# A change to a kernel

A Trainium2 kernel in raw Bass. Each change is traced through the code before it is run; then its result is given, and at the end why.

## The inputs

The reference program's inputs, by name, type and shape:

~~~text
L0_attn_x: float32 [1, 4096, 256]
L0_attn_Wq: float32 [256, 256]
L0_attn_bq: float32 [256]
L0_attn_Wk: float32 [256, 256]
L0_attn_bk: float32 [256]
L0_attn_Wv: float32 [256, 256]
L0_attn_bv: float32 [256]
L0_attn_Wo: float32 [256, 256]
L0_attn_bo: float32 [256]
L0_ffn_wqkv: float32 [2, 256, 1536]
L0_ffn_q_scale: float32 [2, 64]
L0_ffn_k_scale: float32 [2, 64]
L0_ffn_wo: float32 [2, 512, 256]
L0_ffn_ln_g: float32 [2, 256]
L0_ffn_ln_b: float32 [2, 256]
L0_ffn_w1: float32 [2, 256, 1364]
L0_ffn_b1: float32 [2, 1364]
L0_ffn_w2: float32 [2, 682, 256]
L0_ffn_b2: float32 [2, 256]
~~~

## The kernel

This version passes the check below. Parts that the changes do not touch are left out, as marked.

~~~python
from contextlib import ExitStack, contextmanager
import concourse.bass as bass
from concourse import mybir
F32 = mybir.dt.float32
BF16 = mybir.dt.bfloat16
F32R = mybir.dt.float32r
ALU = mybir.AluOpType
ACT = mybir.ActivationFunctionType
AX = mybir.AxisListType
P = 128
S = 4096
E = 256
NT = S // P
C = 512
# ... lines 15 to 19 left out
H, D = 16, 16
# ... lines 21 to 26 left out
ROWS = 64
# ... lines 28 to 50 left out
def layer_norm_and_project(nc, ctx0, X, x, w_qkv, b_cols, b_v, cos, sin, ident, k_parts, q_parts, v_aug, ones, nulls):
    with ExitStack() as ctx:
        def sb(name, shape, dt=F32):
            return ctx.enter_context(nc.sbuf_tensor(name, shape, dt))
# ... lines 55 to 58 left out
        id_sb = sb("pid", [P, P])
# ... lines 60 to 62 left out
        mv = sb("pmv", [P, NT, 2])
        ve = sb("pve", [P, NT])
        half = sb("phalf", [P, TPC])
        rstd = sb("prstd", [P, NT])
# ... lines 67 to 105 left out
        def _(sp):
            for c in range(NC):
                sp.dma_start(X[:, c * TPC:(c + 1) * TPC, :],
                             x[c * C:(c + 1) * C, :].rearrange("(a p) e -> p a e", p=P)).then_inc(x_in[c], 16)
                if c == 0:
                    for dst, src in ((w_sb[:, :, :], w_qkv), (bc_sb[:, :], b_cols), (bv_sb[:, :], b_v),
                                     (id_sb[:, :], ident), (cos_sb[:, :], cos), (sin_sb[:, :], sin)):
                        sp.dma_start(dst, src).then_inc(w_in, 16)
            def chunk(c):
                token, tile = (c * C, c * TPC) if isinstance(c, int) else (sp.snap(c * C), sp.snap(c * TPC))
                for g in range(NG):
                    sp.wait_ge(p2_done, c * NG + g + 1)
                    dst = (q_parts, k_parts)[g // 2]
                    r = g % 2
                    for t in range(NPART):
                        sp.dma_start(dst[8 * r:8 * r + 8, t, :, bass.ds(token, C)],
# ... lines 122 to 137 left out
        def _(pool):
# ... lines 139 to 142 left out
            for c in range(NC):
                pool.wait_ge(aggr_done, c * TPC + TPC)
                pool.tensor_scalar(ve[:, c * TPC:(c + 1) * TPC], mv[:, c * TPC:(c + 1) * TPC, 1], EPS, None, ALU.add).then_inc(pool_ve, 1)
                pool.wait_ge(pool_ve, c + 1)
                pool.tensor_tensor(rstd[:, c * TPC:(c + 1) * TPC], ve[:, c * TPC:(c + 1) * TPC], half[:, :], ALU.pow).then_inc(rstd_done, 1)
            def chunk(c):
                for g in range(NG):
# ... lines 150 to 152 left out
                    pool.tensor_tensor(rot[:, b, :], ta[:, b, :], tb[:, b, :], ALU.add).then_inc(rot_done, 1)
# ... lines 154 to 159 left out
        def _(act):
            def chunk(c):
                act.wait_ge(xn_done, c * TPC + TPC)
                upto(act, t_done, c)
                act.activation(xs[:, :, :], X[:, bass.ds(c * TPC, TPC), :], ACT.Copy).then_inc(xs_done, 1)
# ... lines 165 to 175 left out
        def _(pe):
            pe.wait_ge(w_in, 6 * 16)
            def chunk(c):
                pe.wait_ge(xs_done, c + 1)
                upto(pe, xT_done, c)
                for a in range(TPC):
                    for e in range(EC):
                        last = pe.transpose(ps_t[:, e, a * P:(a + 1) * P], xs[:, a, e * P:(e + 1) * P], id_sb[:, :])
# ... lines 184 to 202 left out
        def _(dve):
            dve.memset(v_sb[:, :, :, D:DV], 1.0).then_inc(ones_set, 1)
            for c in range(NC):
                dve.wait_ge(x_in[c], 16)
                for a in range(TPC):
                    if c > 0 and a == 0:
                        dve.wait_ge(aggr_done, c * TPC)
                    dve.bn_stats(stats[:, a, :], X[:, c * TPC + a, :]).then_inc(stat_done, 1)
# ... lines 211 to 213 left out
            dve.wait_ge(aggr_done, NT)
            for c in range(NC):
                dve.wait_ge(rstd_done, c + 1)
                for a in range(TPC):
                    t = c * TPC + a
                    dve.tensor_scalar(X[:, t, :], X[:, t, :], mv[:, t, 0:1], rstd[:, t:t + 1],
# ... lines 220 to 222 left out
            def chunk(c):
                for g in range(NG):
# ... lines 225 to 229 left out
                    dve.scalar_tensor_tensor(out=ta[:, b, :], in0=ps_p[:, b, 0, :], scalar=bc_sb[:, j:j + 1],
                                             in1=cos_sb[:, bass.ds(c * C, C)], op0=ALU.add, op1=ALU.mult
                                             ).then_inc(rope_done, 1)
                    dve.scalar_tensor_tensor(out=tb[:, b, :], in0=ps_p[:, b, 1, :], scalar=bc_sb[:, j + 2:j + 3],
                                             in1=sin_sb[:, bass.ds(c * C, C)], op0=ALU.add, op1=ALU.mult
# ... lines 235 to 237 left out
                for a in range(TPC):
                    dve.tensor_tensor(v_sb[:, a, :, 0:D], ps_v[:, a, :].rearrange("p (h d) -> p h d", d=D),
                                      bv_sb[:, :].rearrange("p (h d) -> p h d", d=D), ALU.add)
                    last = dve.tensor_tensor(v_sb[:, a, :, DV:VW], ps_v[:, a, :].rearrange("p (h d) -> p h d", d=D)[:, :, 0:VW - DV],
                                             bv_sb[:, :].rearrange("p (h d) -> p h d", d=D)[:, :, 0:VW - DV], ALU.add)
                last.then_inc(vsb_done, 1)
            repeat(dve, NC, chunk)
def pace(order):
# ... lines 246 to 248 left out
    for b, (g, j) in enumerate(order):
# ... lines 250 to 257 left out
    for b, (g, j) in enumerate(order):
# ... lines 259 to 274 left out
def global_attention(nc, k_parts, q_parts, v_aug, o_raw, ident, ones, nulls, identb, mask_k, mask_q):
    with ExitStack() as ctx:
        def sb(name, shape, dt=F32):
            return ctx.enter_context(nc.sbuf_tensor(name, shape, dt))
# ... lines 279 to 283 left out
        vst = [sb(f"vst{i}", [P, NT, GH * VW]) for i in range(2)]
# ... lines 285 to 298 left out
        const_in = sem("g_const_in")
# ... lines 300 to 321 left out
        for s, st in enumerate(plan):
# ... lines 323 to 339 left out
        for s in range(NSTEP):
            for hp, half in enumerate(cut(s)):
# ... lines 342 to 353 left out
        def _(sp):
            for dst, src in ((id_f, ident), (id_b, identb), (mk_sb, mask_k), (mq_sb, mask_q)):
                sp.dma_start(dst[:, :], src).then_inc(const_in, 16)
            for i in range(2):
                for x in range(2):
                    sp.dma_start(kst[i][ROWS * x + KQ:ROWS * x + KM, :, :].bitcast(F32),
                                 ones.rearrange("a (p n) -> a p n", p=PAIRS)).then_inc(const_in, 16)
                    sp.dma_start(kst[i][ROWS * x + KM:ROWS * x + ROWS, :, :].bitcast(F32),
                                 nulls[0:ROWS - KM, :].rearrange("a (p n) -> a p n", p=PAIRS)).then_inc(const_in, 16)
# ... lines 363 to 408 left out
        def _(pool):
            pool.memset(zero[:, :], 0.0).then_inc(zero_set, 1)
            pool.wait_ge(zero_set, 1)
            for b in range(NB):
# ... lines 413 to 416 left out
                pool.tensor_tensor(msplit[:, p, :, 0], negm[:, p, :], zero[:, :], ALU.add).then_inc(m1_done, 1)
# ... lines 418 to 421 left out
        def _(act):
# ... lines 423 to 427 left out
            for s, (b, g, j, i, _, _) in enumerate(plan):
                off = max(0, i - TPC * j) * P
                if s >= PR:
                    act.wait_ge(pv_done, 2 * (s - PR) + 2)
                for hp in range(2):
                    n = 2 * s + hp
                    act.wait_ge(scored, n + 1)
                    act.activation(probs[:, s % PR, 2 * hp:2 * hp + 2, off:C], slots[place["score", n] % SR][:, :, off:C],
# ... lines 436 to 440 left out
        def _(dve):
            dve.memset(ps_o[:, :], 0.0).then_inc(o_zero, 1)
            def do(unit):
                b = unit[1]
                g, j = order[b]
                if unit[0] == "max":
# ... lines 447 to 451 left out
                    dve.tensor_reduce(mp[b % 2][:, h:h + 2, cc:cc + 1], slots[place["max", n] % SR][:, :, 0:width], AX.X, ALU.max
                                      ).then_inc(max_read, 1)
                    if n + 1 == max_last[b]:
# ... lines 455 to 457 left out
                        dve.tensor_reduce(negm[:, b % 2, :], mp[b % 2][:, :, 0:j + 1], AX.X, ALU.max, negate=True
# ... lines 459 to 470 left out
        def _(pe):
            pe.wait_ge(const_in, 12 * 16)
# ... lines 473 to 475 left out
            def need_k(g, j):
                for jj in range(j + 1):
                    if (g, jj) not in seen_k:
                        seen_k.add((g, jj))
                        pe.wait_ge(k_in[g % 2][jj], 16 * 5 * (g // 2 + 1))
            def free(at):
                if at >= SR:
                    kind, n = filled[at - SR]
                    pe.wait_ge(max_read if kind == "max" else exp_done, n + 1)
            def do(unit):
                b = unit[1]
                g, j = order[b]
                if unit[0] == "max":
                    _, _, a, hp, cc = unit
                    n = max_at[unit]
                    at = place["max", n]
                    if b not in seen_q:
                        seen_q.add(b)
                        pe.wait_ge(q_in[q_slot(b)], 16 * 6 * q_use(b))
                    need_k(g, cc)
                    free(at)
                    width = P * (a + 1) if cc == j else C
                    for x in range(2):
                        rows = slice(ROWS * x, ROWS * x + ROWS)
                        last = pe.matmul(slots[at % SR][:, x, 0:width], qst[q_slot(b)][rows, hp, a * P:(a + 1) * P],
                                         kst[g % 2][rows, hp, cc * C:cc * C + width], start=True, stop=True)
                    if cc == j:
                        for x in range(2):
                            last = pe.matmul(slots[at % SR][:, x, a * P:width], id_b[:, :], mq_sb[:, :], start=False, stop=True,
# ... lines 505 to 515 left out
            def score(s, hp):
                b, g, j, i, _, _ = plan[s]
                off = max(0, i - TPC * j) * P
                at = place["score", 2 * s + hp]
# ... lines 520 to 522 left out
                free(at)
                for x in range(2):
                    rows = slice(ROWS * x, ROWS * x + ROWS)
                    last = pe.matmul(slots[at % SR][:, x, off:C], kst[g % 2][rows, hp, i * P:(i + 1) * P],
                                     qst[q_slot(b)][rows, hp, off:C], start=True, stop=True)
                if i >= TPC * j:
                    for x in range(2):
                        last = pe.matmul(slots[at % SR][:, x, off:off + P], id_b[:, :], mk_sb[:, :], start=False, stop=True,
                                         skip_group_check=True)
                last.then_inc(scored, 1)
            def weigh(s, half):
                b, g, j, i, _, _ = plan[s]
                off = max(0, i - TPC * j) * P
# ... lines 536 to 539 left out
                mid = (off + C) // 2
                lo, hi = ((off, mid), (mid, C))[half]
                for h in range(GH):
                    last = pe.matmul(ps_o[32 * h:32 * h + VW, lo:hi], vst[g % 2][:, i, h * VW:(h + 1) * VW],
                                     probs[:, s % PR, h, lo:hi], start=(i == 0 and half == 0), stop=(s == last_step[b]),
# ... lines 545 to 564 left out
def project_out(nc, y_rows, o_raw, w_o, b_o, bcast):
    with ExitStack() as ctx:
        def sb(name, shape, dt=F32):
            return ctx.enter_context(nc.sbuf_tensor(name, shape, dt))
# ... lines 569 to 575 left out
        Y = sb("oy", [P, NT, E])
        ps_d = ctx.enter_context(nc.psum_tensor("ops_d", [P, G, C], F32))
        ps_y = ctx.enter_context(nc.psum_tensor("ops_y", [P, TPC, 512], F32))
        const_in = sem("o_const_in")
# ... lines 580 to 588 left out
        def _(sp):
            sp.dma_start(wo_sb[:, :, :], w_o).then_inc(const_in, 16)
            sp.dma_start(bo_sb[:, :], b_o).then_inc(const_in, 16)
            sp.dma_start(sel[:, :], bcast).then_inc(const_in, 16)
# ... lines 593 to 600 left out
            sp.dma_start(y_rows[:, NT - TPC:NT, :], Y[:, NT - TPC:NT, :]).then_inc(y_stored, 16)
            sp.wait_ge(y_stored, 16 * NC)
        @block.tensor
        def _(pe):
            pe.wait_ge(const_in, 48)
# ... lines 606 to 608 left out
                for g in range(G):
                    pe.matmul(ps_d[:, g, :], sel[:, :], raw[:, g, :], start=True, stop=True).then_inc(den_done, 1)
                upto(pe, y_out, c * TPC)
                for a in range(TPC):
                    for g in range(G):
                        if a == 0:
                            pe.wait_ge(on_done, c * G + g + 1)
                        last = pe.matmul(ps_y[:, a, 0:E], on[:, g, a * P:(a + 1) * P], wo_sb[:, g, :],
                                         start=(g == 0), stop=(g == G - 1))
                    last.then_inc(y_done, 1)
            repeat(pe, NC, chunk)
        @block.vector
        def _(dve):
            dve.wait_ge(const_in, 48)
            def chunk(c):
                for g in range(G):
                    dve.wait_ge(den_done, c * G + g + 1)
                    dve.reciprocal(rec[:, g, :], ps_d[:, g, :]).then_inc(rec_done, 1)
                upto(dve, y_done, c * TPC)
                for g in range(G):
                    dve.wait_ge(rec_done, c * G + g + 1)
                    dve.tensor_tensor(on[:, g, :], raw[:, g, :], rec[:, g, :], ALU.mult).then_inc(on_done, 1)
                for a in range(TPC):
                    dve.wait_ge(y_done, c * TPC + a + 1)
                    dve.tensor_tensor(Y[:, bass.ds(c * TPC + a, 1), :].rearrange("p a e -> p (a e)"),
                                      ps_y[:, a, 0:E], bo_sb[:, :], ALU.add).then_inc(y_out, 1)
            repeat(dve, NC, chunk)
def product3(pe, out, a_hi, a_lo, b_hi, b_lo, start, stop):
# ... lines 637 to 643 stand in the diff
        sem = ctx.enter_context(semaphores(nc, f"a{layer}_"))
        def psum(name, shape):
            return ctx.enter_context(nc.psum_tensor(f"a{layer}_{name}", shape, F32))
        OC = INNER // P
        NI = NT // 2
        N2 = 2 * P
        RW, PR, VR = 6, 4, 10
        HQ = LD // 2
        wq_hi, wq_lo = (sb(f"wq{i}", [P, EC, 3 * INNER], F32R) for i in "hl")
        wo_hi, wo_lo = (sb(f"wo{i}", [P, OC, E], F32R) for i in "hl")
# ... lines 654 to 659 stand in the diff
        blocks = sb("blocks", [P, HQ])
        ones = sb("ones", [P, HQ])
        row1 = sb("row1", [P, P], F32R)
        tab = sb("tab", [P, 4, N2])
        hT_hi, hT_lo = (sb(f"hT{i}", [P, 2, EC, N2 + 1], F32R) for i in "hl")
        t = sb("t", [P, 2, 2, 2, N2])
        rot = sb("rot", [P, 4, 2, N2])
        sq = sb("sq", [P, 4, 2, N2])
        sse = sb("sse", [P, N2])
        ssc = sb("ssc", [P, 2, 4, 4])
        rn = sb("rn", [P, 2, 4, 4])
        rnx = sb("rnx", [P, 2 * 4, 4, HQ])
        QK = sb("QK", [P, 8, RW * P])
        V = sb("V", [P, VR, INNER])
        mx = sb("mx", [P, 2, 4, 2])
        msp = sb("msp", [P, 2, 2, 4, HQ], F32R)
        negm = sb("negm", [P, 2, RW * P], F32R)
        PT = sb("PT", [P, PR, 4, 2 * N2])
        rec = sb("rec", [P, 2, N2])
        on = sb("on", [P, OC, N2])
        oT_hi, oT_lo = (sb(f"oT{i}", [P, OC, N2], F32R) for i in "hl")
        stage = PT[:, 0:2, :, :].rearrange("p a b c -> p (a b c)")
        SU = psum("SU", [P, 4, 512])
        BP = [psum(f"BP{i}", [P, 2, N2]) for i in range(2)]
        B6 = psum("B6", [P, 512])
        B7 = psum("B7", [P, 512])
        const_in, wq_in, wo_in = sem("const_in"), sem("wq_in"), sem("wo_in")
        wh_done, wl_done, set_done, nsc_done = sem("wh_done"), sem("wl_done"), sem("set_done"), sem("nsc_done")
        half_set, clear_done = sem("half_set"), sem("clear_done")
        tab_in = sem("tab_in")
        (xt_done, hh_done, hl_done, p_done, sq_done, rope_done, rot_done, ss_done, sse_done, sst_done, ssc_done, rn_done, rnx_done,
         bc_done, nrm_done, v_done, vc_done, s1_done, max_done, mh_done, ml_done, mt_done, nm_done, s2_done, exp_done,
         av_done, rec_done, on_done, ohi_done, olo_done, wo_done, x2_done) = [sem(n) for n in (
             "xt", "hh", "hl", "p", "sq", "rope", "rot", "ss", "sse", "sst", "ssc", "rn", "rnx", "bc", "nrm", "v", "vc", "s1",
             "max", "mh", "ml", "mt", "nm", "s2", "exp", "av", "rec", "on", "ohi", "olo", "wo", "x2")]
        def live(k):
            return 0 <= k < NI
        def win(w):
            return 0 <= w < NT
        def last_pair(kb):
            return min((kb + 1) // 2, NI - 1)
        def spans(w, n):
            a = w % RW
            if a + n <= RW:
                return [(a * P, 0, n * P)]
            return [(a * P, 0, (RW - a) * P), (0, (RW - a) * P, (a + n - RW) * P)]
        block = ctx.enter_context(nc.Block())
# ... lines 707 to 713 stand in the diff
            sp.dma_start(stage[:, 0:OC * E], w_o).then_inc(wo_in, 16)
            for k in range(NI):
                if k >= 1:
                    sp.wait_ge(rope_done, 16 * k)
                sp.dma_start(tab[:, :, :], rope[:, k, :, :]).then_inc(tab_in, 16)
        @block.gpsimd
        def _(pool):
            pool.memset(half[:, :], -0.5).then_inc(half_set, 1)
            pool.memset(msp[:, :, :, :, :].rearrange("p a b c d -> p (a b c d)").bitcast(F32), 0.0).then_inc(set_done, 1)
            pool.memset(ones[:, :], 1.0).then_inc(set_done, 1)
            pool.wait_ge(half_set, 1)
            for k in range(NI + 4):
                p = k - 4
                if live(p):
                    pool.wait_ge(ohi_done, p + 1)
                    if p >= 1:
                        pool.wait_ge(wo_done, p)
                    pool.tensor_tensor(oT_lo[:, :, :].rearrange("p a b -> p (a b)"), on[:, :, :].rearrange("p a b -> p (a b)"),
                                       oT_hi[:, :, :].rearrange("p a b -> p (a b)").bitcast(F32), ALU.subtract
                                       ).then_inc(olo_done, 1)
                if live(k):
                    for g in range(4):
                        n = 4 * k + g
                        pool.wait_ge(rope_done, 4 * (n + 1))
                        if k >= 1:
                            pool.wait_ge(nrm_done, 2 * (k - 1) + g // 2 + 1)
                        pool.tensor_tensor(rot[:, g, :, :].rearrange("p a b -> p (a b)"),
                                           t[:, n % 2, 0, :, :].rearrange("p a b -> p (a b)"),
                                           t[:, n % 2, 1, :, :].rearrange("p a b -> p (a b)"), ALU.add).then_inc(rot_done, 1)
# ... lines 743 to 748 left out
        def _(act):
# ... lines 750 to 755 left out
            def weights(kb):
                for b in range(2):
                    act.wait_ge(s2_done, kb + 1)
                    if b == 0 and kb >= PR:
                        act.wait_ge(av_done, 2 * (last_pair(kb - PR) + 1))
                    w = N2 if kb + 1 < NT else P
                    act.activation(PT[:, kb % PR, 2 * b:2 * b + 2, :].rearrange("p i (q c) -> p i q c", q=2)[:, :, :, 0:w],
                                   SU[:, 2 * b:2 * b + 2, :].rearrange("p i (q c) -> p i q c", q=2)[:, :, :, 0:w],
                                   ACT.Exp).then_inc(exp_done, 1)
            def turn_max(w):
# ... lines 766 to 768 left out
                act.activation(negm[:, :, (w % RW) * P:(w % RW + 1) * P], B7[:, 0:N2].rearrange("p (q c) -> p q c", q=2), ACT.Copy
# ... lines 770 to 780 left out
            for k in range(NI + 4):
# ... lines 782 to 794 left out
                if live(k):
                    act.wait_ge(xt_done, k + 1)
                    if k >= 2:
                        act.wait_ge(v_done, 2 * (k - 1))
                    if k >= 1:
                        act.wait_ge(hh_done, 2 * k)
                        act.activation(hT_hi[:, k % 2, 1, 0:1], hT_hi[:, 1 - k % 2, 1, N2:N2 + 1].bitcast(F32), ACT.Copy
                                       ).then_inc(hh_done, 1)
                    else:
                        act.activation(hT_hi[:, 0, 1, 0:1], msp[:, 0, 0, 0, HQ - 1:HQ].bitcast(F32), ACT.Copy).then_inc(hh_done, 1)
                    act.activation(hT_hi[:, k % 2, :, 1:N2 + 1], B7[:, :].rearrange("p (e n) -> p e n", e=EC), ACT.Copy
                                   ).then_inc(hh_done, 1)
                if win(2 * k - 5):
                    weights(2 * k - 5)
                if win(2 * k - 3):
                    turn_max(2 * k - 3)
                if live(k):
                    take_v(2 * k)
                    squares(4 * k)
                    squares(4 * k + 1)
                    squares(4 * k + 2)
                    squares(4 * k + 3)
                    take_v(2 * k + 1)
                if win(2 * k - 4):
                    weights(2 * k - 4)
                if live(k):
                    act.wait_ge(ss_done, k + 1)
                    if k >= 1:
                        act.wait_ge(sst_done, k)
                    act.activation(sse[:, :], B6[:, 0:N2], ACT.Copy).then_inc(sse_done, 1)
                if win(2 * k - 2):
# ... lines 826 to 832 stand in the diff
            def mask_unit():
                for i in range(4):
# ... lines 835 to 857 stand in the diff
                mask_unit()
                a = (kb % RW) * P
                runs = spans(kb, 2 if kb + 1 < NT else 1)
                for q in range(2):
                    for at, off, n in runs:
                        for i in range(4):
                            rows = slice(32 * i, 32 * i + 32)
                            pe.matmul(SU[:, i, q * N2 + off:q * N2 + off + n], row1[rows, :], negm[rows, q, at:at + n],
                                      start=False, stop=False, tile_position=(32 * i, 0), skip_group_check=True)
                for q in range(2):
                    for d in range(2):
                        for at, off, n in runs:
                            for i in range(4):
                                rows = slice(32 * i, 32 * i + 32)
                                last = pe.matmul(SU[:, i, q * N2 + off:q * N2 + off + n], QK[rows, 4 * q + 2 + d, a:a + P],
                                                 QK[rows, 4 * q + d, at:at + n], start=False, stop=(d == 1),
                                                 tile_position=(32 * i, 0), skip_group_check=True)
                last.then_inc(s2_done, 1)
            def turn_max(w):
                pe.wait_ge(ml_done, w + 1)
                if w >= 1:
                    pe.wait_ge(nm_done, w)
                k = (w + 3) // 2
                if live(k):
                    pe.wait_ge(hh_done, 2 * (k + 1))
                    pe.wait_ge(hl_done, 2 * (k + 1))
                for q in range(2):
                    last = pe.transpose(B7[:, q * P:(q + 1) * P],
                                        msp[:, w % 2, q, :, :].rearrange("p a b -> p (a b)").bitcast(F32), id_sb[:, :])
                last.then_inc(mt_done, 1)
            def project(k, g):
# ... lines 889 to 896 left out
                for d in range(2):
                    col = (g % 2) * INNER + (g // 2) * N2 + d * P
                    for e in range(EC):
                        tok = slice(1 - e, 1 - e + N2)
# ... lines 901 to 903 left out
            def values(n):
# ... lines 905 to 914 left out
                for e in range(EC):
                    lo = 1 - e + (n % 2) * P
                    last = product3(pe, B6[:, :], hT_hi[:, k % 2, e, lo:lo + P], hT_lo[:, k % 2, e, lo:lo + P],
                                    wq_hi[:, e, 2 * INNER:3 * INNER], wq_lo[:, e, 2 * INNER:3 * INNER], e == 0, e == EC - 1)
                last.then_inc(v_done, 1)
            def weigh(p, q):
# ... lines 921 to 926 left out
                if q == 0:
                    pe.wait_ge(exp_done, 2 * (2 * p + 2))
                    pe.wait_ge(vc_done, 2 * p + 2)
                    pe.wait_ge(nm_done, min(2 * k - 1, NT))
# ... lines 931 to 935 left out
                parts = [(kb, pc, oc, n) for kb, pc, oc, n in ((2 * p - 1, P, 0, P), (2 * p, 0, 0, N2), (2 * p + 1, 0, P, P))
                         if kb >= 0]
                for d in range(3):
                    for j, (kb, pc, oc, n) in enumerate(parts):
                        for i in range(4):
                            h = 4 * q + i
                            out = BP[q][32 * i:32 * i + 32, d, oc:oc + n] if d < 2 else sums[32 * i:32 * i + 32, oc:oc + n]
                            v = V[:, kb % VR, h * LD + HQ * d:h * LD + HQ * d + HQ] if d < 2 else ones[:, :]
                            last = pe.matmul(out, v, PT[:, kb % PR, i, q * N2 + pc:q * N2 + pc + n],
# ... lines 945 to 947 left out
            for k in range(NI + 4):
                if win(2 * k - 3):
                    score_max(2 * k - 3)
                if live(k):
                    if k >= 4:
                        pe.wait_ge(rec_done, 2 * (k - 4) + 1)
                    if k >= 2:
                        pe.wait_ge(nm_done, min(2 * k - 3, NT))
                    for e in range(EC):
                        for a in range(2):
                            last = pe.transpose(B7[:, e * N2 + a * P:e * N2 + (a + 1) * P],
                                                X[:, 2 * k + a, e * P:(e + 1) * P], id_sb[:, :])
                    last.then_inc(xt_done, 1)
                if live(k - 1):
                    c = k - 1
                    pe.wait_ge(rnx_done, c + 1)
                    for b in range(2):
# ... lines 965 to 968 left out
                        for g in range(2):
                            for a in range(2):
                                last = pe.transpose(BP[b][:, g, a * P:(a + 1) * P],
                                                    rnx[:, 4 * a + 2 * b + g, :, :].rearrange("p h o -> p (h o)"), id_sb[:, :])
# ... lines 973 to 996 left out
                if win(2 * k - 4):
                    score_turned(2 * k - 4)
                if live(k):
                    pe.wait_ge(sq_done, 4 * k + 4)
                    pe.wait_ge(vc_done, 2 * k + 2)
                    for d in range(2):
                        for g in range(4):
                            last = pe.matmul(B6[32 * g:32 * g + 32, 0:N2], blocks[:, :], sq[:, g, d, :], start=(d == 0),
                                             stop=(d == 1), tile_position=(0, 32 * g), skip_group_check=True)
                    last.then_inc(ss_done, 1)
                if win(2 * k - 2):
                    turn_max(2 * k - 2)
                if live(k):
                    pe.wait_ge(sse_done, k + 1)
                    for a in range(2):
                        last = pe.transpose(B6[:, a * P:(a + 1) * P], sse[:, a * P:(a + 1) * P], id_sb[:, :])
                    last.then_inc(sst_done, 1)
                if live(k - 3):
                    weigh(k - 3, 0)
                    weigh(k - 3, 1)
        @block.vector
        def _(dve):
            dve.memset(blocks[:, :], 0.0).then_inc(clear_done, 1)
            dve.memset(row1[:, :].bitcast(F32), 0.0).then_inc(clear_done, 1)
            dve.wait_ge(clear_done, 2)
            for i in range(4):
                dve.memset(blocks[32 * i:32 * i + 32, i:i + 1], 1.0).then_inc(set_done, 1)
                dve.memset(row1[32 * i:32 * i + 2, :].bitcast(F32), 1.0).then_inc(set_done, 1)
# ... lines 1025 to 1031 stand in the diff
                              wo_hi[:, :, :].rearrange("p a b -> p (a b)").bitcast(F32), ALU.subtract).then_inc(wl_done, 1)
            dve.wait_ge(nsc_done, 1)
            dve.wait_ge(set_done, 10)
            def row_max(w):
                dve.wait_ge(s1_done, w + 1)
# ... lines 1037 to 1047 stand in the diff
                lo = msp[:, w % 2, :, :, 1].rearrange("p q i -> p i q")
                dve.tensor_scalar(hi, mx[:, w % 2, :, :], -1.0, None, ALU.mult).then_inc(mh_done, 1)
                dve.wait_ge(mh_done, w + 1)
                dve.scalar_tensor_tensor(out=lo, in0=mx[:, w % 2, :, :], scalar=-1.0, in1=hi.bitcast(F32),
                                         op0=ALU.mult, op1=ALU.subtract).then_inc(ml_done, 1)
            def turn(k, g):
                n = 4 * k + g
                dve.wait_ge(sq_done, n + 1)
                if g == 0:
                    dve.wait_ge(tab_in, 16 * (k + 1))
                if n >= 2:
                    dve.wait_ge(rot_done, n - 1)
                qk = g % 2
                a, b = BP[g % 2][:, 0, :], BP[g % 2][:, 1, :]
                cos, sin = tab[:, 2 * qk, :], tab[:, 2 * qk + 1, :]
                for dst, src, s, table in ((t[:, n % 2, 0, 0, :], a, sc_sb[:, 2 * qk:2 * qk + 1], cos),
                                           (t[:, n % 2, 0, 1, :], b, sc_sb[:, 2 * qk + 1:2 * qk + 2], cos),
                                           (t[:, n % 2, 1, 0, :], b, nsc[:, 2 * qk + 1:2 * qk + 2], sin),
                                           (t[:, n % 2, 1, 1, :], a, sc_sb[:, 2 * qk:2 * qk + 1], sin)):
                    dve.scalar_tensor_tensor(out=dst, in0=src, scalar=s, in1=table, op0=ALU.mult, op1=ALU.mult
                                             ).then_inc(rope_done, 1)
            for k in range(NI + 4):
                if win(2 * k - 3):
                    row_max(2 * k - 3)
                if live(k):
                    dve.wait_ge(hh_done, 2 * k + 2)
                    if k >= 2:
                        dve.wait_ge(v_done, 2 * (k - 1))
                    if k >= 1:
                        dve.wait_ge(hl_done, 2 * k)
                        dve.tensor_copy(hT_lo[:, k % 2, 1, 0:1], hT_lo[:, 1 - k % 2, 1, N2:N2 + 1].bitcast(F32)).then_inc(hl_done, 1)
                    else:
                        dve.tensor_copy(hT_lo[:, 0, 1, 0:1], msp[:, 0, 0, 0, HQ - 1:HQ].bitcast(F32)).then_inc(hl_done, 1)
                    dve.tensor_tensor(hT_lo[:, k % 2, :, 1:N2 + 1], B7[:, :].rearrange("p (e n) -> p e n", e=EC),
                                      hT_hi[:, k % 2, :, 1:N2 + 1].bitcast(F32), ALU.subtract).then_inc(hl_done, 1)
                if live(k - 1):
                    c = k - 1
                    at = (2 * c % RW) * P
                    for b in range(2):
# ... lines 1087 to 1090 left out
                        dve.tensor_tensor(QK[:, 4 * b:4 * b + 4, at:at + N2].rearrange("p (g d) n -> p g d n", g=2),
                                          rot[:, 2 * b:2 * b + 2, :, :],
                                          BP[b][:, :, :].rearrange("p g (o n) -> p g o n", o=1).broadcast_to([P, 2, 2, N2]),
                                          ALU.mult).then_inc(nrm_done, 1)
                if live(k - 4):
                    p = k - 4
                    dve.wait_ge(wo_done, p + 1)
                    xt = X[:, 2 * p:2 * p + 2, :].rearrange("p a e -> p (a e)")
                    dve.tensor_tensor(xt, B6[:, :], xt, ALU.add).then_inc(x2_done, 1)
# ... lines 1100 to 1104 left out
                if live(k):
# ... lines 1106 to 1110 left out
                    dve.tensor_scalar(ssc[:, :, :, :], B6[:, 0:N2].rearrange("p (a g c) -> p a g c", a=2, g=4)[:, :, :, 0:4],
                                      1e-24, None, ALU.max).then_inc(ssc_done, 1)
                if live(k - 3):
                    p = k - 3
                    for q in range(2):
                        dve.wait_ge(av_done, 2 * p + q + 1)
                        dve.reciprocal(rec[:, q, :], (B7, B6)[q][:, 0:N2]).then_inc(rec_done, 1)
# ... lines 1118 to 1120 left out
                        dve.tensor_tensor(on[:, 2 * q:2 * q + 2, :], BP[q][:, :, :],
                                          rec[:, q, :].rearrange("p (o n) -> p o n", o=1).broadcast_to([P, 2, N2]), ALU.mult
                                          ).then_inc(on_done, 1)
def mlp_layer(nc, layer, X, w_1, w_2, b_1, ln_cols, b_2, ident, shift, carry):
    with ExitStack() as ctx:
        def sb(name, shape, dt=F32):
            return ctx.enter_context(nc.sbuf_tensor(f"m{layer}_{name}", shape, dt))
        sem = ctx.enter_context(semaphores(nc, f"m{layer}_"))
        def psum(name, shape):
            return ctx.enter_context(nc.psum_tensor(f"m{layer}_{name}", shape, F32))
# ... lines 1131 to 1136 left out
        id_sb = sb("id", [P, P])
# ... lines 1138 to 1142 left out
        idle = sb("idle", [P, 1])
# ... lines 1144 to 1157 left out
        const_in, w1_in, w2_in = sem("const_in"), sem("w1_in"), sem("w2_in")
# ... lines 1159 to 1169 left out
        def tile(k, a):
            return X[:, bass.ds(k * TPC + a, 1), :]
        block = ctx.enter_context(nc.Block())
        @block.sync
        def _(sp):
            sp.dma_start(stage[:, :], w_1).then_inc(w1_in, 16)
            for dst, src in ((b1_sb, b_1), (ln_sb, ln_cols), (b2_sb, b_2), (id_sb, ident), (sh_sb, shift), (ca_sb, carry)):
                sp.dma_start(dst[:, :], src).then_inc(const_in, 16)
# ... lines 1178 to 1199 left out
        def _(act):
# ... lines 1201 to 1204 left out
            act.wait_ge(const_in, 6 * 16)
# ... lines 1206 to 1224 left out
        def _(pe):
            pe.wait_ge(const_in, 6 * 16)
            pe.wait_ge(wh_done, 2)
            pe.wait_ge(wl_done, 2)
            def slot(k):
# ... lines 1230 to 1255 left out
                if live(k):
                    pe.wait_ge(hn_done, 2 * TPC * (k + 1))
                    upto(pe, hf_done, k * EC)
                    for e in range(EC):
                        for a in range(TPC):
                            last = pe.transpose(bank_t[:, e, a * P:(a + 1) * P], hn[:, a, e * P:(e + 1) * P], id_sb[:, :])
# ... lines 1262 to 1275 left out
        def _(dve):
            for i, (hi, lo, s, n) in enumerate(((w1_hi, w1_lo, w1_in, EC * 2 * HP), (w2_hi, w2_lo, w2_in, HC * E))):
                dve.wait_ge(wh_done, i + 1)
                dve.tensor_tensor(lo[:, :, :].rearrange("p a b -> p (a b)"), stage[:, 0:n],
                                  hi[:, :, :].rearrange("p a b -> p (a b)").bitcast(F32), ALU.subtract).then_inc(wl_done, 1)
            dve.wait_ge(const_in, 6 * 16)
            def slot(k):
                c = k - 1
                if live(k):
# ... lines 1285 to 1290 left out
                    dve.memset(idle[:, :], 0.0)
# ... lines 1292 to 1294 left out
                    dve.tensor_scalar(ve[:, :], mv[:, :, 1], EPS, None, ALU.add).then_inc(ve_done, 1)
# ... lines 1296 to 1302 left out
                if live(c):
                    upto(dve, x3_done, c * TPC)
                    for a in range(TPC):
                        dve.tensor_tensor(xb[:, a, :], tile(c, a).rearrange("p a e -> p (a e)"), b2_sb[:, :], ALU.add
                                          ).then_inc(xb_done, 1)
                    for m in range(HC):
# ... lines 1309 to 1315 left out
                        dve.scalar_tensor_tensor(out=uf[:, m % 2, :], in0=bank_u[(2 * m + 1) % UR][:, :],
                                                 scalar=b1_sb[:, m:m + 1], in1=gl[:, m % 2, :], op0=ALU.add, op1=ALU.mult
# ... lines 1318 to 1332 left out
                if live(c):
# ... lines 1334 to 1336 left out
                    for a in range(TPC):
                        dve.tensor_tensor(tile(c, a).rearrange("p a e -> p (a e)"), bank_y[:, a, :], xb[:, a, :], ALU.add
                                          ).then_inc(x3_done, 1)
            slots(dve, slot)
def gate(nc, X, y_rows, x, out):
    with ExitStack() as ctx:
        x0 = ctx.enter_context(nc.sbuf_tensor("f_x0", [P, NT, E], F32))
        sg = ctx.enter_context(nc.sbuf_tensor("f_sg", [P, NT, E], F32))
        pr = ctx.enter_context(nc.sbuf_tensor("f_pr", [P, NT, E], F32))
        Y = ctx.enter_context(nc.sbuf_tensor("f_y", [P, NT, E], F32))
# ... lines 1347 to 1353 left out
        def rows(d, c):
            return d[c * C:(c + 1) * C, :].rearrange("(a p) e -> p a e", p=P)
        @block.sync
        def _(sp):
            for c in range(NC):
                sp.dma_start(part(Y, c), part(y_rows, c)).then_inc(y_in[c], 16)
                sp.dma_start(part(x0, c), rows(x, c)).then_inc(x_in[c], 16)
            for c in range(NC):
                sp.wait_ge(sum_done, c + 1)
                sp.dma_start(rows(out, c), part(pr, c)).then_inc(stored, 16)
            sp.wait_ge(stored, 16 * NC)
        @block.scalar
        def _(act):
            for c in range(NC):
                act.activation(part(sg, c), part(X, c), ACT.Silu).then_inc(silu_done, 1)
        @block.vector
        def _(dve):
            for c in range(NC):
                dve.wait_ge(silu_done, c + 1)
                dve.wait_ge(y_in[c], 16)
                dve.tensor_tensor(part(sg, c), part(Y, c), part(sg, c), ALU.mult).then_inc(prod_done, 1)
                dve.wait_ge(prod_done, c + 1)
                dve.wait_ge(x_in[c], 16)
                dve.tensor_tensor(part(pr, c), part(sg, c), part(x0, c), ALU.add).then_inc(sum_done, 1)
def build(nc, t, out, stop=99):
    X = nc.alloc_sbuf_tensor("X", [P, NT, E], F32)
    y_rows = nc.dram_tensor("y_rows", [P, NT, E], F32).ap()
    k_parts = nc.dram_tensor("k_parts", [H, NPART, D, S], F32).ap()
    q_parts = nc.dram_tensor("q_parts", [H, NPART, D, S], F32).ap()
    ones = nc.dram_tensor("ones_rows", [2, 2 * S], F32).ap()
    nulls = nc.dram_tensor("null_rows", [16, 2 * S], F32).ap()
    v_aug = nc.dram_tensor("v_aug", [G, P, NT, GH * VW], F32).ap()
    o_raw = nc.dram_tensor("o_raw", [G, NC, P, C], F32).ap()
    layer_norm_and_project(nc, None, X, t["x"], t["w_qkv"], t["b_cols"], t["b_v"], t["cos"], t["sin"], t["ident"],
                           k_parts, q_parts, v_aug, ones, nulls)
    global_attention(nc, k_parts, q_parts, v_aug, o_raw, t["ident"], ones, nulls,
                     *(t[n].bitcast(BF16) for n in ("identb", "mask_k", "mask_q")))
    project_out(nc, y_rows, o_raw, t["w_o"], t["b_o"], t["bcast"])
# ... lines 1392 to 1398 stand in the diff
def lay_out(inp):
    import numpy as np
    f = {k: np.asarray(v) for k, v in inp.items()}
    arr = {}
    def bf16_bits(w):
        return (w.astype(np.float32).view(np.uint32) >> 16).astype(np.uint16)
    def rows(w):
        return np.ascontiguousarray(w.reshape(-1, P, w.shape[1]).transpose(1, 0, 2))
    pair = np.arange(E).reshape(-1, 2)[:, ::-1].reshape(-1)
    wq, wk, wv = f["L0_attn_Wq"], f["L0_attn_Wk"], f["L0_attn_Wv"]
    bq, bk = f["L0_attn_bq"], f["L0_attn_bk"]
    arr["x"] = np.ascontiguousarray(f["L0_attn_x"].reshape(S, E))
    arr["w_qkv"] = rows(np.concatenate([wq.T, wq[pair].T, wk.T, wk[pair].T, wv.T], axis=1))
    arr["b_cols"] = np.ascontiguousarray(np.concatenate([b.reshape(EC, P) for b in (bq, bq[pair], bk, bk[pair])]).T)
    arr["b_v"] = np.ascontiguousarray(np.broadcast_to(f["L0_attn_bv"], (P, E)))
    inv = (1.0 / np.float32(10000.0) ** (np.arange(D // 2, dtype=np.float32) / (D // 2))).astype(np.float32)
    ang = (np.arange(S, dtype=np.float32)[:, None] * inv[None, :]).astype(np.float32).astype(np.float64)
    cos, sin = np.repeat(np.cos(ang), 2, axis=1), np.repeat(np.sin(ang), 2, axis=1)
    sin[:, 0::2] *= -1.0
    arr["cos"] = np.ascontiguousarray(np.tile(cos.T, (P // D, 1)).astype(np.float32))
    arr["sin"] = np.ascontiguousarray(np.tile(sin.T, (P // D, 1)).astype(np.float32))
    arr["ident"] = np.eye(P, dtype=np.float32)
    arr["identb"] = bf16_bits(np.eye(P))
    r, c = np.arange(P)[:, None], np.arange(P)[None, :]
    arr["mask_k"] = bf16_bits(np.where(r > c, MASKED, 0.0))
    arr["mask_q"] = bf16_bits(np.where(c > r, MASKED, 0.0))
    wo = np.zeros((P, G, E), np.float32)
    for g in range(G):
# ... lines 1427 to 1429 left out
    arr["w_o"] = wo
    arr["b_o"] = np.ascontiguousarray(np.broadcast_to(f["L0_attn_bo"], (P, E)))
    for l in range(DEPTH):
        n = str(l)
        by_half = np.arange(INNER).reshape(2, 4, 2, LD // 2).transpose(0, 2, 1, 3).reshape(-1)
        wqkv = f["L0_ffn_wqkv"][l]
        arr["w_lqkv" + n] = rows(np.concatenate([wqkv[:, by_half], wqkv[:, INNER + by_half], wqkv[:, 2 * INNER:]], axis=1)
                                 ).reshape(P, -1)
        arr["w_lo" + n] = rows(f["L0_ffn_wo"][l][by_half]).reshape(P, -1)
        qs, ks = f["L0_ffn_q_scale"][l], f["L0_ffn_k_scale"][l]
        arr["rope_scale" + n] = np.ascontiguousarray(np.tile(np.concatenate([qs.reshape(2, -1), ks.reshape(2, -1)]).T, (4, 1)))
        w1, b1 = f["L0_ffn_w1"][l], f["L0_ffn_b1"][l]
        w1p, b1p = np.zeros((E, 2, HP), np.float32), np.zeros((2, HP), np.float32)
        w1p[:, :, :HID], b1p[:, :HID] = w1.reshape(E, 2, HID), b1.reshape(2, HID)
        arr["w_1" + n] = rows(w1p.reshape(E, 2 * HP)).reshape(P, -1)
        arr["b_1" + n] = np.ascontiguousarray(b1p.reshape(2 * HC, P).T)
        w2p = np.zeros((HP, E), np.float32)
        w2p[:HID] = f["L0_ffn_w2"][l]
        arr["w_2" + n] = rows(w2p).reshape(P, -1)
        arr["ln" + n] = np.ascontiguousarray(np.concatenate(
            [f["L0_ffn_ln_g"][l].reshape(EC, P), f["L0_ffn_ln_b"][l].reshape(EC, P)]).T)
        arr["b_2" + n] = np.ascontiguousarray(np.broadcast_to(f["L0_ffn_b2"][l], (P, E)))
    hd = np.arange(0, LD, 2, dtype=np.float32)
    freq = (np.arange(S, dtype=np.float32)[:, None] * (1.0 / np.float32(10000.0) ** (hd / LD)).astype(np.float32)[None, :])
    freq = freq.astype(np.float64)
    base = (hd.astype(np.float64) + 0.4 * LD) / (1.4 * LD)
    grow = base[None, :] ** ((np.arange(S)[:, None] - S // 2) / (P / 2.0))
    table = np.stack([8.0 * np.cos(freq) * grow, 8.0 * np.sin(freq) * grow, np.cos(freq) / grow, np.sin(freq) / grow])
# ... lines 1458 to 1463 stand in the diff
    arr["bcast"] = (r == 32 * (c // 32) + D).astype(np.float32)
    return arr
def kernel(**inputs):
    import concourse.bacc as bacc
    from concourse.bass_utils import run_bass_kernel_spmd
    arrays = lay_out(inputs)
    nc = bacc.Bacc("TRN2", target_bir_lowering=False, num_devices=1)
    t = {n: nc.dram_tensor("in_" + n, a.shape, mybir.dt.from_np(a.dtype), kind="ExternalInput").ap()
         for n, a in arrays.items()}
    out = nc.dram_tensor("out", (S, E), F32, kind="ExternalOutput").ap()
    build(nc, t, out)
    r = run_bass_kernel_spmd(nc, [{"in_" + n: a for n, a in arrays.items()}], core_ids=[0])
    return r.results[0]["out"].reshape(1, S, E)
~~~

## The check

Each version is built for the chip and then run in the instruction-level simulator with its race detector on. The run must end, and the outputs must be finite and agree with the reference within bounds. A version can fail by a data race, a semaphore race, a deadlock, NaN or inf, wrong values, a read of memory that it has not written, or a refusal by the build. The simulator fills memory that was never written with NaN and refuses most reads of bytes that still belong to an earlier tile. The race detector takes semaphore waits and drains, with what follows from them, as order. Queue order serves between TensorE's matmuls and transposes, except in the row-tile case below; on another engine it does not order a compute instruction's write after an earlier compute instruction's read, whatever the distance. It also counts as data races, when nothing orders them, two engines on one PSUM bank and 32-partition quadrant, reads included; two matmuls from different row tiles of one tiling mode into one bank and quadrant; and two Pool instructions in which different Q7 cores both read or both write the same 16 partitions, the cores being counted from each operand's start partition. A wait on an engine's compute instruction covers its earlier compute instructions. Most reads of SBUF or PSUM bytes last written under another tensor's name are refused, padding included.

## Change 1, to the kernel above

~~~diff
--- before.py
+++ after.py
@@ -637,7 +637,7 @@
     pe.matmul(out, a_hi, b_hi, start=start, stop=False)
     pe.matmul(out, a_hi, b_lo, start=False, stop=False)
     return pe.matmul(out, a_lo, b_hi, start=False, stop=stop)
-def local_attention_layer(nc, layer, X, w_qkv, w_o, rope, scale_cols, ident, identb, window_mask):
+def local_attention_layer(nc, layer, X, w_qkv, w_o, rope, scale_cols, ident, identb, window_mask, window_mask_f):
     with ExitStack() as ctx:
         def sb(name, shape, dt=F32):
             return ctx.enter_context(nc.sbuf_tensor(f"a{layer}_{name}", shape, dt))
@@ -654,6 +654,8 @@
         id_sb = sb("id", [P, P])
         idb_sb = sb("idb", [P, P], BF16)
         mask = sb("mask", [P, 2 * N2], BF16)
+        mask_f = sb("maskf", [P, N2])
+        idle = sb("idle", [P, 1])
         sc_sb = sb("sc", [P, 4])
         nsc = sb("nsc", [P, 4])
         half = sb("half", [P, 2 * 16])
@@ -707,7 +709,8 @@
         @block.sync
         def _(sp):
             sp.dma_start(stage[:, 0:EC * 3 * INNER], w_qkv).then_inc(wq_in, 16)
-            for dst, src in ((id_sb[:, :], ident), (idb_sb[:, :], identb), (mask[:, :], window_mask), (sc_sb[:, :], scale_cols)):
+            for dst, src in ((id_sb[:, :], ident), (idb_sb[:, :], identb), (mask[:, :], window_mask), (sc_sb[:, :], scale_cols),
+                             (mask_f[:, :], window_mask_f)):
                 sp.dma_start(dst, src).then_inc(const_in, 16)
             sp.wait_ge(wh_done, 1)
             sp.wait_ge(wl_done, 1)
@@ -826,7 +829,7 @@
                     turn_max(2 * k - 2)
         @block.tensor
         def _(pe):
-            pe.wait_ge(const_in, 64)
+            pe.wait_ge(const_in, 80)
             pe.wait_ge(wh_done, 2)
             pe.wait_ge(wl_done, 2)
             pe.wait_ge(set_done, 10)
@@ -835,23 +838,22 @@
                     pe.matmul(SU[:, i, :], idb_sb[:, :], mask[:, :], start=True, stop=False, skip_group_check=True)
             def score_max(w):
                 if w >= 1:
-                    pe.wait_ge(max_done, 2 * w)
+                    pe.wait_ge(max_done, 8 * w)
                 if w >= 3:
                     pe.wait_ge(exp_done, 2 * (w - 2))
-                mask_unit()
                 a = (w % RW) * P
                 for q in range(2):
                     pe.wait_ge(nrm_done, 2 * (w // 2) + q + 1)
                     for d in range(2):
-                        for at, off, n in (spans(w - 1, 2) if w else [(0, P, P)]):
+                        for s, (at, off, n) in enumerate(spans(w - 1, 2) if w else [(0, P, P)]):
                             for i in range(4):
                                 rows = slice(32 * i, 32 * i + 32)
                                 last = pe.matmul(SU[:, i, q * N2 + off:q * N2 + off + n], QK[rows, 4 * q + d, a:a + P],
-                                                 QK[rows, 4 * q + 2 + d, at:at + n], start=False, stop=(d == 1),
+                                                 QK[rows, 4 * q + 2 + d, at:at + n], start=(q == 0 and d == 0 and s == 0), stop=(d == 1),
                                                  tile_position=(32 * i, 0), skip_group_check=True)
                 last.then_inc(s1_done, 1)
             def score_turned(kb):
-                pe.wait_ge(max_done, 2 * min(kb + 3, NT))
+                pe.wait_ge(max_done, 8 * min(kb + 3, NT))
                 if kb >= 1:
                     pe.wait_ge(exp_done, 2 * kb)
                 pe.wait_ge(nm_done, min(kb + 2, NT))
@@ -1025,7 +1027,7 @@
             dve.wait_ge(wh_done, 1)
             dve.tensor_tensor(wq_lo[:, :, :].rearrange("p a b -> p (a b)"), stage[:, 0:EC * 3 * INNER],
                               wq_hi[:, :, :].rearrange("p a b -> p (a b)").bitcast(F32), ALU.subtract).then_inc(wl_done, 1)
-            dve.wait_ge(const_in, 64)
+            dve.wait_ge(const_in, 80)
             dve.tensor_scalar(nsc[:, :], sc_sb[:, :], -1.0, None, ALU.mult).then_inc(nsc_done, 1)
             dve.wait_ge(wh_done, 2)
             dve.tensor_tensor(wo_lo[:, :, :].rearrange("p a b -> p (a b)"), stage[:, 0:OC * E],
@@ -1037,11 +1039,12 @@
                 if w >= 2:
                     dve.wait_ge(ml_done, w - 1)
                 lo = 0 if w else P
-                for b in range(2):
-                    dve.tensor_reduce(mx[:, w % 2, 2 * b:2 * b + 2, :],
-                                      SU[:, 2 * b:2 * b + 2, :].rearrange("p i (q c) -> p i q c", q=2)[:, :, :, lo:N2],
-                                      AX.X, ALU.max).then_inc(max_done, 1)
-                dve.wait_ge(max_done, 2 * (w + 1))
+                dve.memset(idle[:, :], 0.0)
+                for i in range(4):
+                    for q in range(2):
+                        dve.tensor_tensor_reduce(SU[:, i, q * N2 + lo:(q + 1) * N2], SU[:, i, q * N2 + lo:(q + 1) * N2], mask_f[:, lo:N2], 1.0, -3.0e38,
+                                                 ALU.add, ALU.max, mx[:, w % 2, i, q:q + 1]).then_inc(max_done, 1)
+                dve.wait_ge(max_done, 8 * (w + 1))
                 if w >= 2:
                     dve.wait_ge(mt_done, w - 1)
                 hi = msp[:, w % 2, :, :, 0].rearrange("p q i -> p i q")
@@ -1392,7 +1395,7 @@
     for layer in range(DEPTH):
         n = str(layer)
         local_attention_layer(nc, layer, X, t["w_lqkv" + n], t["w_lo" + n], t["rope"], t["rope_scale" + n], t["ident"],
-                              t["identb"].bitcast(BF16), t["window_mask"].bitcast(BF16))
+                              t["identb"].bitcast(BF16), t["window_mask"].bitcast(BF16), t["window_mask_f"])
         mlp_layer(nc, layer, X, t["w_1" + n], t["w_2" + n], t["b_1" + n], t["ln" + n], t["b_2" + n], t["ident"],
                   t["shift"], t["carry"])
     gate(nc, X, y_rows, t["x"], out)
@@ -1458,6 +1461,7 @@
     table = table.reshape(4, NT // 2, 2 * P, LD // 2).transpose(3, 1, 0, 2).astype(np.float32)
     arr["rope"] = np.ascontiguousarray(np.tile(table, (4, 1, 1, 1)))
     both = np.concatenate([np.where(c < r, MASKED, 0.0), np.where(c > r, MASKED, 0.0)], 1)
+    arr["window_mask_f"] = np.ascontiguousarray(both.astype(np.float32))
     arr["window_mask"] = bf16_bits(np.tile(both, (1, 2)))
     arr["shift"] = (c == r + 1).astype(np.float32)
     arr["carry"] = ((r == P - 1) & (c == 0)).astype(np.float32)
~~~

### Trace

1. The diff, hunk by hunk.
 - Signature: a `window_mask_f` argument is added.
 - Allocation: `mask_f` [P, 256] fp32 and `idle` [P, 1] fp32 join SBUF.
 - SP: a fifth constant DMA increments `const_in`, whose total rises from 64 to 80.
 - PE and DVE: their `const_in` waits become 80.
 - `score_max`: `mask_unit()` goes, `start` becomes `(q == 0 and d == 0 and s == 0)`, and the wait becomes `8 * w`.
 - `score_turned`: its wait becomes `8 * min(kb + 3, NT)`.
 - `row_max`: two reduces become one memset and eight `tensor_tensor_reduce`, writing SU in place and `mx`.
 - `build` and `lay_out`: the new array is passed and created.

2. Does SBUF still hold everything? The printed operands give HQ = 32, LD = 64, INNER = 512, EC = 2, OC = 4, NT = 32.
 - X 32768; wq pair 24576; wo pair 8192: 65536.
 - id 512, idb 256, mask 1024, mask_f 1024, idle 4, sc 16, nsc 16, half 128: 68516.
 - blocks 128, ones 128, row1 512, tab 4096, hT pair 8224: 81604.
 - t, rot, sq 24576; sse 1024; ssc and rn 256; rnx 4096: 111556.
 - QK 24576, V 20480, mx 64, msp 2048, negm 6144: 164868.
 - PT 32768, rec 2048, on 4096, oT pair 8192: 211972.
 The Trainium skill's SBUF page gives 224 less 16 KiB, about 208 KiB, or 212992 bytes. The sum leaves 1020 bytes. Rounding idle, sc, nsc and the two hT tiles to 32 bytes adds 92, leaving 928. The kernel fits, narrowly. Small constants reserved by the builder are not visible, but only a reserve near a kilobyte would break it.

3. Are the constants there before use? Five DMAs give 5 * 16 = 80. DVE reaches `dve.wait_ge(const_in, 80)` before the main loop, so `mask_f` has landed before `row_max(0)`. Only the full total meets either changed wait. Hidden ACT lines 750 to 755 might wait on `const_in`; they are left out. The array `both` concatenates two 128 by 128 blocks, giving [128, 256] fp32, the shape of `mask_f`.

4. Does accumulation start correctly without the mask? SU is [P, 4, 512] fp32, so index i is exactly one 2 KiB bank.
 - w = 0: the span is (0, P, P). For q = 0, d = 0, each bank i receives a start matmul at columns 128:256, clearing the bits of all 512 columns on four quadrants. Its d = 1 matmul adds. For q = 1, d = 0, columns 384:512 have clear bits and are overwritten; d = 1 adds.
 - w = 1: `spans(0, 2)` gives (0, 0, 256). q = 0 starts at 0:256, and q = 1, d = 0 overwrites 256:512.
 - w = 6: `spans(5, 2)` gives (640, 0, 128) and (0, 128, 128). With s = 0 the bank is cleared at d = 0. With s = 1, start is false and columns 128:256 have clear bits, so they are overwritten. At d = 1 both runs add. q = 1 behaves likewise without another clear.
 - w = 31: 30 % 6 = 0 gives the single run (0, 0, 256), as at w = 1.
 No second start falls in a bank while its partial sum is live. Data that DVE left there cannot be added, since VectorE writes do not set bits and the start has cleared them.

5. Could two row tiles meet in one bank? Tile (32 * i, 0) writes only bank i, here and in `score_turned`. The full-array `mask_unit` of `score_turned` enters after its `max_done` wait, which implies the DVE passes and hence the preceding `s1_done` matmuls are finished. In the other direction, `score_max(w)` waits for `exp_done` 2 * (w - 2), meaning weights through kb = w - 3 have consumed the preceding turned scores. Row tiles remain separated.

6. Do the enlarged counts match? Each `row_max` increments eight times: 4 i by 2 q.
 - `score_max(1)` waits for 8, so row_max(0) is finished.
 - `score_turned(0)` waits for 24, so row_max(0), (1) and (2) are finished.
 - `score_turned(10)` waits for 104, through row_max(12).
 - `score_turned(30)` and `(31)` wait for 256, the final total of 32 * 8.
 DVE waits for 8, 16, ..., 256 on itself. A leftover count of two would let PE through early, but both printed PE waits were changed. Other sections of PE are partly left out; no printed line there waits on `max_done`.

7. Is the new SU write a race or a bank collision? DVE begins after `s1_done` reaches w + 1. PE next writes SU only behind max_done for that w: `score_max(w + 1)` needs 8 * (w + 1), and `score_turned(w - 2)` needs the same. ACT reads SU only after `s2_done`, which follows that PE wait. The following score_max waits for both exp increments before DVE can be released again. PE, DVE and ACT therefore take turns on all four banks.

8. Are the operands legal? `in0` and output are PSUM fp32 and `in1` is SBUF fp32, so there is one PSUM tensor input and a four-byte PSUM write. Widths are 128 at w = 0 (`lo` = P) and 256 later, equal on all three tensors. The in-place overlap is exact, element for element, and a PSUM operand excludes the two-port mode. At w = 0 only columns 128:256 and 384:512 are read, exactly those written. The call passes multiplier 1.0, seed -3.0e38, add then max, and a [P, 1] result. The Trainium skill does not say how this instruction orders its arguments, which leaves a builder risk.

9. Is `mx` safe? Each of eight calls writes its own `mx[:, w % 2, i, q:q + 1]`. The self wait for 8 * (w + 1) precedes `hi` and `lo`, covering the accumulator output. Reuse at w = 2 waits for `ml_done` 1, which follows both readers of w = 0. At w = 31 it waits for 30, covering w = 29, the same half. The memset on `idle` has no reader, and each one is covered by that trip's later self wait, so successive writes are ordered.

10. Are the values the same? Query r is the partition. The first block masks previous keys c < r and the second masks c > r, the pattern formerly supplied through the identity matmul. Unmasked entries gain 0.0. Every row keeps at least its own diagonal key, so the max is finite and far above the seed. DVE alters only scores that are discarded: `score_turned` still calls `mask_unit` with start=True and rebuilds SU.

11. Do dependencies close a cycle? Waits keep their targets in units of windows; only the multiplier changed. For k = 2, row_max(1) needs score_max(1), which needs row_max(0). No edge was added between engines.

12. The forecast is a pass. The riskiest new access is the in-place DVE write to SU, closed by the two `max_done` waits at 8 per window together with `exp_done` before `score_max`. Remaining doubt lies in the thin SBUF margin, hidden waits and the form of the reduce call.

Verdict before the run: it passes the check (chance of passing: 80 in 100).

### Result

The version passed the check. It also gave the right result on a Trainium2 chip.

## Why change 1 passed

A near version failed with a data race:

~~~text
RaceCondition: Single-core race (core 0)
WRITE(a0_junk) without proper synchronization with prior op WRITE(a0_junk) which is DVE instruction #1584, but this WRITE is only synchronized with DVE instructions through #1574.
Prior Instruction I-27124 : DVE TENSOR_TENSOR_REDUCE_ADD_MAX out=[dt.bfloat16@a0_junk_set+128:[[256, 128], [1, 128]], dt.float32@a0_mx_set:[[16, 128], [1, 1]]] in=[dt.float32@a0_SU_set+128:[[2048, 128], [1, 128]], dt.float32@a0_maskf_set+128:[[256, 128], [1, 128]], -300000000000000000000000000000000000000, 1] isa_opcode=174 verify=True op_name=TENSOR_TENSOR_REDUCE_ADD_MAX rd1_en=True subdim=0 shape=CustomDveShape.TTSS imm2=0.0 row=1 perf_max=0 stateful=False 
[cut]
~~~

From that version to this one:

~~~diff
--- before.py
+++ after.py
@@ -656,5 +656,4 @@
         mask = sb("mask", [P, 2 * N2], BF16)
         mask_f = sb("maskf", [P, N2])
-        junk = sb("junk", [P, N2], BF16)
         idle = sb("idle", [P, 1])
         sc_sb = sb("sc", [P, 4])
@@ -1044,5 +1043,5 @@
                 for i in range(4):
                     for q in range(2):
-                        dve.tensor_tensor_reduce(junk[:, lo:N2], SU[:, i, q * N2 + lo:(q + 1) * N2], mask_f[:, lo:N2], 1.0, -3.0e38,
+                        dve.tensor_tensor_reduce(SU[:, i, q * N2 + lo:(q + 1) * N2], SU[:, i, q * N2 + lo:(q + 1) * N2], mask_f[:, lo:N2], 1.0, -3.0e38,
                                                  ALU.add, ALU.max, mx[:, w % 2, i, q:q + 1]).then_inc(max_done, 1)
                 dve.wait_ge(max_done, 8 * (w + 1))
~~~

The new reduce writes a full elementwise result besides its max, and eight of them run on DVE per `row_max` with no wait between them. That output is where the change could most easily break.

Here the output is `SU[:, i, q * N2 + lo:(q + 1) * N2]`. The index i picks one of four banks and q one half of it, so the eight outputs are disjoint. Each call overwrites exactly what it alone reads. The maxima go to separate `mx[:, w % 2, i, q:q + 1]`. Between windows, `dve.wait_ge(max_done, 8 * (w + 1))` and then `s1_done` order the next writes. PE restarts SU only behind its `max_done` waits, now `8 * w` and `8 * min(kb + 3, NT)`.

The near version sent all eight outputs to `junk[:, lo:N2]`. The message shows the prior write, #1584, filling 128 elements from offset 128 of `a0_junk`. Its `a0_SU_set+128` input is the slice i = 0, q = 0 with `lo` = P. The later write was synchronized with DVE only through #1574. The part of the message shown does not print that later instruction; it is likely the next reduce of the same `row_max`. The deciding rule is the check's, and the message shows it at work: two DVE writes to the same bytes need a wait or an explicit drain between them, and queue order does not serve.

The trace in hindsight. The forecast was right. Steps 6 and 7 carry most of it, ordering DVE against PE and ACT on SU. One risk was left open: step 8 compares each output with its own input, and step 9 separates only `mx`. Neither asks whether the eight elementwise outputs overlap one another, which is what failed in the near version; the i and q indices in SU close it. Recounted: 211972 bytes, the counts 8, 24, 104 and 256, and the spans at w = 6 all hold. The result settles the doubts about the thin SBUF margin, the argument order of `tensor_tensor_reduce` and the left-out waits. The chip run gave the right result too.

To carry over. When a DVE reduction is replaced by a fused form that also writes an elementwise output, check that output across every call issued between two waits: a shared scratch tile needs an ordering that disjoint slices do not.
